# A change to a kernel

A Trainium2 kernel in raw Bass. Each change is traced through the code before it is run; then its result is given, and at the end why.

## The inputs

From the reference program:

~~~python
kernel_name = 'mk_cond_resid_d2_seqx_r4_5b225a'
~~~

The reference program's inputs, by name, type and shape:

~~~text
x: float32 [2, 1024, 256]
cond_1024: float32 [2, 256]
L0_cond_base_layer: float32 [256, 256]
L0_cond_w1: float32 [256, 256]
L0_cond_b1: float32 [256]
L0_cond_w2: float32 [256, 4096]
L0_cond_b2: float32 [4096]
L0_cond_ln_g: float32 [256]
L0_cond_ln_b: float32 [256]
L1_cond_Wx: float32 [256, 256]
L1_cond_Wh: float32 [256, 256]
L1_cond_b: float32 [256]
~~~

## The kernel

This version passes the check below. Parts that the changes do not touch are left out, as marked.

~~~python
from contextlib import ExitStack
import numpy as np
import concourse.bass as bass
from concourse import mybir
F32, F16 = mybir.dt.float32, mybir.dt.float16
ACT, ALU = mybir.ActivationFunctionType, mybir.AluOpType
P = 128
NB = 2
T = 1024
D = 256
NM = D // P
RANK = 8
COLS = NM * NB
BLOCK = 32
HALF = BLOCK // 2
NBLOCK = T // BLOCK
SCALE = 256.0
LN_EPS = 1e-5
A, B = 0, 1
def cond_recurrence(nc, x, cond, base, w1, b1, w2, b2, ln_g, ln_b, wx, wh, b, out):
    ctx = ExitStack()
    with ctx:
        def sb(name, shape, dt=F32):
            return ctx.enter_context(nc.sbuf_tensor(name, shape, dt))
        def pb(name, shape, dt=F32):
            return ctx.enter_context(nc.psum_tensor(name, shape, dt))
        def sem(name):
            return ctx.enter_context(nc.semaphore(name))
        ident = sb("ident", [P, P])
        ident16 = sb("ident16", [P, P], F16)
        wh_f = sb("wh_f", [P, NM, D])
# ... lines 32 to 35 left out
        wh_s = sb("wh_s", [P, 2, NM, D], F16)
# ... lines 37 to 61 left out
        ab_t = sb("ab_t", [NB * 4 * RANK, 4, P], F16)
        xa_s = sb("xa_s", [NB * 4 * RANK, 2, NB, BLOCK], F16)
        x_in = sb("x_in", [P, P])
        x_f = sb("x_f", [P, BLOCK, NM, NB])
        x_s = sb("x_s", [P, 2, NM, NB, BLOCK], F16)
        y_new = sb("y_new", [P, BLOCK, NM, NB])
        y_cur = sb("y_cur", [P, BLOCK, NM, NB])
        y_s = sb("y_s", [P, 2, BLOCK, NM, NB], F16)
        h_f = sb("h_f", [P, BLOCK, COLS])
        h_pre = sb("h_pre", [P, 2, NM, NB], F16)
        h_rnd = sb("h_rnd", [P, 2, NM, NB], F16)
        h_lo = sb("h_lo", [P, 2, NM, NB], F16)
        o_sum = sb("o_sum", [P, HALF * COLS])
        o_row = sb("o_row", [HALF * COLS, P])
        acc = [pb(f"acc{par}", [P, 512]) for par in range(2)]
        pre = [pb(f"pre{half}", [P, NM, 512]) for half in range(2)]
        p_w = pb("p_w", [P, 512])
        p_f = pb("p_f", [P, 512])
        s_cond, s_vec, s_w1, s_b2, s_base = sem("s_cond"), sem("s_vec"), sem("s_w1"), sem("s_b2"), sem("s_base")
        s_w2 = [sem(f"s_w2_{n}") for n in range(4 * NM)]
        s_wh, s_wx, s_b, s_bw = sem("s_wh"), sem("s_wx"), sem("s_b"), sem("s_bw")
        s_ident = sem("s_ident")
        s_ones = sem("s_ones")
        s_hi = sem("s_hi")
        s_split = sem("s_split")
        s_bparts = sem("s_bparts")
        s_var = sem("s_var")
# ... lines 89 to 106 left out
        s_xahi = sem("s_xahi")
        s_xas = sem("s_xas")
        s_layhi = sem("s_layhi")
        s_layer = sem("s_layer")
        s_link = sem("s_link")
# ... lines 112 to 114 left out
        s_hrnd = [sem("s_hrndA"), sem("s_hrndB")]
        s_hf = [sem("s_hfA"), sem("s_hfB")]
        s_hlo = [sem("s_hloA"), sem("s_hloB")]
        s_hkeep = [sem("s_hkeepA"), sem("s_hkeepB")]
        s_fill = sem("s_fill")
        s_b2turn, s_b2seed = sem("s_b2turn"), sem("s_b2seed")
        s_xhi0, s_yhi0, s_ylo0, s_yrest = sem("s_xhi0"), sem("s_yhi0"), sem("s_ylo0"), sem("s_yrest")
        s_zero = sem("s_zero")
        s_laysum, s_mark, s_basein = sem("s_laysum"), sem("s_mark"), sem("s_basein")
        s_seed = [sem("s_seed0"), sem("s_seed1")]
        s_xload = sem("s_xload")
        s_xfree = sem("s_xfree")
        s_xturn = sem("s_xturn")
        s_xsplit = sem("s_xsplit")
        s_ymm = sem("s_ymm")
        s_ysplit = sem("s_ysplit")
        s_osum = sem("s_osum")
        s_oturn = sem("s_oturn")
        s_orow = sem("s_orow")
        s_store = sem("s_store")
        s_ofree = sem("s_ofree")
        s_own = sem("s_own")
        W2_PIECES = [(q, k) for q in range(4) for k in range(NM)]
        W2_PARTS = [(q, k, 0, P) for q, k in W2_PIECES[:-1]] + [(3, 1, 0, P // 2), (3, 1, P // 2, P)]
        def columns(q, d0=0, d1=P):
            return slice((q * P + d0) * RANK, (q * P + d1) * RANK)
        x_rows = x.rearrange("b t (m p) -> t m b p", p=P)
        out_rows = out.rearrange("b t (m p) -> t m b p", p=P)
        cols = lambda ap: ap.rearrange("p t m b -> p (t m b)")
        def take(eng, s, n):
            eng.wait_ge(s, n)
            eng.sem_clear(s)
        PARTS = [(0, 0), (1, 0), (0, 1), (1, 1)]
        LAYER = [(bb, mo, ki, pw, px) for bb in range(NB) for mo in range(NM) for ki in range(NM) for pw, px in PARTS]
        PRODUCTS = [(mo, None, 0, 0) for mo in range(NM)] + [(mo, ki, pw, py) for mo in range(NM) for ki in range(NM)
                                                             for pw, py in PARTS]
        INPUT = sorted(PRODUCTS, key=lambda product: product[0])
        TILES = [(mo, ki) for mo in range(NM) for ki in range(NM)]
        LAYER_SHARE = (0, 8, 13, 18, 25, 32)
        FILL, FIRST_FILL, LAYERS, SEED = 2, 6, 8, 10
        def z_cols(half, u):
            at = (half * (HALF // 2) + u // 2) * COLS
            return slice(at, at + COLS)
        block = ctx.enter_context(nc.Block())
        @block.sync
        def _(sync):
            def load_w2(n):
                q, k = W2_PIECES[n]
                sync.dma_start(w2_f[:, k, columns(q)], w2[k * P:(k + 1) * P, columns(q)]).then_inc(s_w2[n], 16)
            sync.dma_start(cond_r[:, :], cond).then_inc(s_cond, 16)
            sync.dma_start(vec_r[2 * NM:3 * NM, :], b1.rearrange("(m p) -> m p", p=P)).then_inc(s_vec, 16)
            sync.dma_start(b2_q[:, :], b2.rearrange("(q n) -> q n", q=4)).then_inc(s_b2, 16)
            load_w2(0)
            sync.dma_start(w1_f[:, :, :], w1.rearrange("(k p) n -> p k n", p=P)).then_inc(s_w1, 16)
            for n in range(1, len(W2_PIECES)):
                load_w2(n)
                if n == 3:
                    sync.dma_start(x_in[:, :], x_rows[0:BLOCK]).then_inc(s_xload, 16)
            sync.dma_start(base_f[:, :, :], base.rearrange("(k p) n -> p k n", p=P)).then_inc(s_base, 16)
            sync.dma_start(wh_f[:, :, :], wh.rearrange("(k p) n -> p k n", p=P)).then_inc(s_wh, 16)
            sync.dma_start(wx_f[:, :, :], wx.rearrange("(k p) n -> p k n", p=P)).then_inc(s_wx, 16)
            sync.wait_ge(s_xfree, 1)
            sync.dma_start(x_in[:, :], x_rows[BLOCK:2 * BLOCK]).then_inc(s_xload, 16)
            sync.sem_inc(s_ofree, 1)
            def store(q, t0, more=True):
                sync.wait_ge(s_orow, q + 1)
                sync.dma_start(out_rows[t0], o_row[:, :]).then_inc(s_store, 16)
                sync.wait_ge(s_store, (q + 1) * 16)
                if more:
                    sync.sem_inc(s_ofree, 1)
            with sync.Fori(0, NBLOCK - 2) as i:
                sync.wait_ge(s_xfree, i + 2)
                sync.dma_start(x_in[:, :], x_rows[bass.ds((i + 2) * BLOCK, BLOCK)]).then_inc(s_xload, 16)
                for half in range(2):
                    store(i * 2 + half, bass.ds(i * BLOCK + half * HALF, HALF))
            for q in range(2 * (NBLOCK - 2), 2 * NBLOCK):
                store(q, slice(q * HALF, (q + 1) * HALF), more=q < 2 * NBLOCK - 1)
        @block.gpsimd
        def _(pool):
            nc.gpsimd.memset(ident[:, :], 0.0).then_inc(s_ident, 1)
            nc.gpsimd.memset(ident16[:, :], 0.0).then_inc(s_ident, 1)
            nc.gpsimd.memset(ones[:, :], 1.0).then_inc(s_ones, 1)
            nc.gpsimd.memset(b_w[:, :], 0.0).then_inc(s_ones, 1)
            nc.gpsimd.memset(ab_st[:, :, :, :, :], 0.0).then_inc(s_ones, 1)
            pool.wait_ge(s_ident, 2)
            for e in (ident, ident16):
                nc.gpsimd.affine_select(out=e[:, :], in_=e[:, :], compare_op=ALU.not_equal, fill=1.0,
                                        base=0, pattern=[[-1, P]], channel_multiplier=1).then_inc(s_ident, 1)
            pool.dma_start(b_row[:, :], b.rearrange("(a n) -> a n", a=1)).then_inc(s_b, 16)
            def step(n, ins):
                ins.then_inc(s_bparts, 1)
                pool.wait_ge(s_bparts, n)
            pool.wait_ge(s_b, 16)
            step(1, nc.gpsimd.tensor_scalar(b_row[:, :], b_row[:, :], SCALE, None, ALU.mult))
            step(2, nc.gpsimd.tensor_copy(b_parts[:, 0, :], b_row[:, :]))
            step(3, nc.gpsimd.tensor_sub(b_rest[:, :], b_row[:, :], b_parts[:, 0, :]))
            step(4, nc.gpsimd.tensor_copy(b_parts[:, 1, :], b_rest[:, :]))
            step(5, nc.gpsimd.tensor_sub(b_parts[:, 2, :], b_rest[:, :], b_parts[:, 1, :]))
            pool.wait_ge(s_ones, 2)
            pool.dma_start(b_w[0:3, :], b_parts[0:1, :, :]).then_inc(s_bw, 16)
        @block.tensor
        def _(pe):
            turned = [0]
            def turn_x():
                turned[0] += 1
                pe.wait_ge(s_xload, 16 * turned[0])
                nc.tensor.transpose(p_w[:, 0:P], x_in[:, :], ident[:, :]).then_inc(s_xturn, 1)
            def turn_out(last=False):
                pe.wait_ge(s_osum, 1)
                if not last:
                    pe.sem_clear(s_osum)
                nc.tensor.transpose(p_w[0:HALF * COLS, 0:P], o_sum[:, :], ident[:, :]).then_inc(s_oturn, 1)
            def layer_products(todo):
                py = p_w[:, P:2 * P].rearrange("p (m b t) -> p m b t", m=NM, b=NB)
                for bb, mo, ki, pw, px in todo:
                    last = nc.tensor.matmul(py[:, mo, bb, :], lay_s[:, pw, bb, ki, mo * P:(mo + 1) * P],
                                            x_s[:, px, ki, bb, :], start=(bb, mo, ki, pw, px) == LAYER[0],
                                            stop=True, skip_group_check=True)
                return last
            def input_products(half, todo):
                t = slice(half * HALF, (half + 1) * HALF)
                for mo, ki, pw, py in todo:
                    dst = pre[half][:, mo, 0:HALF * NB]
                    out_channels = slice(mo * P, (mo + 1) * P)
                    if ki is None:
                        last = nc.tensor.matmul(dst, b_w[:, out_channels], ones[:, :], start=True, stop=True,
                                                skip_group_check=True)
                    else:
                        last = nc.tensor.matmul(dst, wx_s[:, pw, ki, out_channels], y_s[:, py, t, ki, :],
                                                start=False, stop=True, skip_group_check=True)
                return last
            def share(todo, n, k):
                return todo[k * n:(k + 1) * n]
            def state_products(todo, h):
                for pw, mo, ki in todo:
                    last = nc.tensor.matmul(pre[A][:, mo, 0:NB], wh_s[:, pw, ki, mo * P:(mo + 1) * P], h[:, 0, ki, :],
                                            start=False, stop=True, skip_group_check=True)
                return last
            def clear_states(half):
                pe.sem_clear(s_hpre[half])
                pe.sem_clear(s_hrnd[half])
            def chain_step(half, u, last=False):
                par = u % 2
                full = acc[par][:, z_cols(half, u)].rearrange("p (m b) -> p m b", b=NB)
                def onto(dst, pw, mo, ki, h):
                    return nc.tensor.matmul(dst, wh_s[:, pw, ki, mo * P:(mo + 1) * P], h[:, par, ki, :],
                                            start=False, stop=True, skip_group_check=True)
                for ki in range(NM):
                    pe.wait_ge(s_hpre[half], NM * u + ki + 1)
                    for mo in range(NM):
                        for pw in range(2):
                            onto(full[:, mo, :], pw, mo, ki, h_pre)
                if not last:
                    pe.wait_ge(s_hrnd[half], u + 1)
                    for mo in range(NM):
                        for ki in range(NM):
                            done = onto(pre[half][:, mo, u * NB:(u + 1) * NB], 0, mo, ki, h_rnd)
                        done.then_inc(s_presum[half], 1)
                pe.wait_ge(s_hlo[half], u + 1)
                for mo, ki in TILES:
                    done = onto(full[:, mo, :], 0, mo, ki, h_lo)
                done.then_inc(s_sum[half], 1)
            def half_steps(half, first=False, last=False):
                for u in range(1 if first else 0, HALF):
                    if SEED <= u < SEED + 2 and not (last and half == B):
                        take(pe, s_seed[u % 2], 1)
                    if first and u < 3:
                        pe.wait_ge(s_seed[u % 2], 1)
                    chain_step(half, u, last=last and half == B and u == HALF - 1)
                    if first and 3 <= u < 5:
                        pe.sem_clear(s_seed[u % 2])
                    if u == 1 and not first:
                        turn_out()
                    fill = u - (FIRST_FILL if first else FILL)
                    if 0 <= fill < 3 and not (last and half == B):
                        if fill == 0 and half == B:
                            take(pe, s_ysplit, 1)
                        if first and fill == 0:
                            pe.wait_ge(s_layer, 2 * NB)
                            pe.wait_ge(s_yrest, 1)
                        filled = input_products(1 - half, share(INPUT, 6, fill))
                        if fill == 2:
                            filled.then_inc(s_fill, 1)
                    if u == 6 and not first:
                        clear_states(1 - half)
                    if u == 7 and not first:
                        pe.sem_clear(s_hlo[1 - half])
                    if half == A and not last:
                        if u == 5:
                            turn_x()
                        if u == LAYERS + 1:
                            take(pe, s_xsplit, 1)
                        if LAYERS < u <= LAYERS + 5:
                            begin, end = LAYER_SHARE[u - LAYERS - 1:u - LAYERS + 1]
                            product = layer_products(LAYER[begin:end])
                        if u == LAYERS + 5:
                            product.then_inc(s_ymm, 1)
# ... lines 312 to 325 left out
            pe.wait_ge(s_vec, 48)
            nc.tensor.transpose(p_w[:, 64:64 + 3 * NM], vec_r[:, :], ident[0:3 * NM, 0:3 * NM]).then_inc(s_turn0, 1)
            pe.wait_ge(s_norm, 1)
            for k in range(NM):
# ... lines 330 to 333 left out
            nc.tensor.matmul(acc[0][:, 64:64 + P], ident16[:, :], zeros[:, 0:P],
                             start=True, stop=True, skip_group_check=True).then_inc(s_b2turn, 1)
            for k in range(NM):
                marked = nc.tensor.matmul(pre[B][:, 1, k * D:(k + 1) * D], ident16[:, :], zeros, start=k == 0,
# ... lines 338 to 359 left out
            def turn_ab(side, bank):
                for k in range(NM):
                    q = 2 * side + k
                    done = nc.tensor.matmul(pre[A][0:NB * 4 * RANK, bank, k * P:(k + 1) * P],
                                            ab_st[:, q].rearrange("p b s r -> p (b s r)"), ident16[:, :],
                                            start=k == 0, stop=True, skip_group_check=True)
                done.then_inc(s_abt, 1)
# ... lines 367 to 378 left out
            for bb in range(NB):
                rows = slice(bb * 4 * RANK, (bb + 1) * 4 * RANK)
                for ki in range(NM):
                    for px in range(2):
                        xa = nc.tensor.matmul(acc[1][rows, bb * BLOCK:(bb + 1) * BLOCK],
                                              ab_st[:, ki, bb].rearrange("p s r -> p (s r)"), x_s[:, px, ki, bb, :],
                                              start=ki + px == 0, stop=True, skip_group_check=True)
            xa.then_inc(s_xa, 1)
            turn_ab(0, 1)
            pe.sem_clear(s_xsplit)
            pe.wait_ge(s_abts, 1)
            pe.wait_ge(s_xas, 1)
            for mo in range(NM):
                for px in range(2):
                    product = nc.tensor.matmul(py[:, mo, :], ab_t[:, 2 + mo, :],
                                               xa_s[:, px, :, :].rearrange("p b t -> p (b t)"),
                                               start=False, stop=True, skip_group_check=True)
            product.then_inc(s_ymm, 1)
            for par in range(2):
                nc.tensor.matmul(acc[par][:, 0:HALF * COLS], ident16[:, :], ident16[:, 0:HALF * COLS], start=True,
                                 stop=True, skip_group_check=True)
            pe.wait_ge(s_abts, 2)
            pe.wait_ge(s_bw, 16)
            input_products(A, [product for product in INPUT if product[1] is None])
            pe.wait_ge(s_hi, 2)
            pe.wait_ge(s_hpre[A], NM)
            state_products([(0, mo, ki) for mo, ki in TILES], h_pre)
            pe.wait_ge(s_hlo[A], 1)
            state_products([(0, mo, ki) for mo, ki in TILES], h_lo)
            pe.wait_ge(s_split, 3)
            state_products([(1, mo, 0) for mo in range(NM)], h_pre)
            pe.wait_ge(s_yhi0, 1)
            input_products(A, [product for product in INPUT if product[1] is not None and product[3] == 0])
            pe.wait_ge(s_ylo0, 1)
            input_products(A, [product for product in INPUT if product[1] is not None and product[3] == 1])
            pe.wait_ge(s_split, 4)
            for mo in range(NM):
                state_products([(1, mo, 1)], h_pre).then_inc(s_presum[A], 1)
            pe.wait_ge(s_basein, 1)
            for bb in range(NB):
                rows = slice(bb * 4 * RANK, (bb + 1) * 4 * RANK)
                for k in range(NM):
                    product = nc.tensor.matmul(pre[B][:, bb, k * D:(k + 1) * D], ab_t[rows, k, :],
                                               ab_t[rows, 2:4, :].rearrange("p k d -> p (k d)"), start=False,
                                               stop=True, skip_group_check=True)
                product.then_inc(s_laysum, 1)
            half_steps(A, first=True)
            for _ in range(NBLOCK - 2):
                half_steps(B)
                half_steps(A)
            half_steps(B)
            half_steps(A, last=True)
            half_steps(B, last=True)
            turn_out(last=True)
        @block.scalar
        def _(act):
            def give_pre(n, m, src, func, scale):
                nc.scalar.activation(h_pre[:, n % 2, m, :], src, func, scale=scale).then_inc(s_hpre[(n // HALF) % 2], 1)
            def give_h(n, src, func, scale, rounded=True, final=False):
                half = (n // HALF) % 2
                if not final:
                    nc.scalar.activation(p_f[:, 0:COLS], src, func, scale=scale).then_inc(s_hf[half], 1)
                if rounded:
                    nc.scalar.activation(h_rnd[:, n % 2].rearrange("p m b -> p (m b)"), src, func,
                                         scale=scale).then_inc(s_hrnd[half], 1)
                nc.scalar.activation(h_f[:, (n - 1) % BLOCK, :], src, func, scale=scale).then_inc(s_hkeep[half], 1)
            def layer_high(bb, k):
                act.wait_ge(s_laysum, bb + 1)
                nc.scalar.copy(lay_s[:, 0, bb, k, :], pre[B][:, bb, k * D:(k + 1) * D]).then_inc(s_layhi, 1)
            def first_step():
                act.wait_ge(s_seed[0], 1)
                for m in range(NM):
                    give_pre(1, m, pre[A][:, m, 0:NB], ACT.Tanh, 1.0 / SCALE)
                src = pre[A][:, :, 0:NB]
                nc.scalar.activation(p_f[:, 0:COLS].rearrange("p (m b) -> p m b", b=NB), src, ACT.Tanh,
                                     scale=1.0 / SCALE).then_inc(s_hf[A], 1)
                nc.scalar.activation(h_f[:, 0, :].rearrange("p (m b) -> p m b", b=NB), src, ACT.Tanh,
                                     scale=1.0 / SCALE).then_inc(s_hkeep[A], 1)
                nc.scalar.activation(h_rnd[:, 1], src, ACT.Tanh, scale=1.0 / SCALE).then_inc(s_hrnd[A], 1)
            def half_block(half, first=False, last=False):
                for u in range(1 if first else 0, HALF):
                    final = last and u == HALF - 1
                    n = half * HALF + u + 1
                    if not final:
                        for m in range(NM):
                            act.wait_ge(s_presum[half], NM * u + m + 1)
                            give_pre(n, m, pre[half][:, m, u * NB:(u + 1) * NB], ACT.Tanh, 1.0 / SCALE)
                    act.wait_ge(s_sum[half], u if first else u + 1)
                    give_h(n, acc[u % 2][:, z_cols(half, u)], ACT.Tanh, 1.0 / SCALE,
                           rounded=not (last and u >= HALF - 2), final=final)
                    if u == 1 and not first:
                        act.sem_clear(s_presum[1 - half])
                        act.sem_clear(s_sum[1 - half])
                    if first and u < NM * NB:
                        layer_high(u // NM, u % NM)
                    if first and u == 6:
                        act.wait_ge(s_yrest, 1)
                        nc.scalar.copy(y_cur[:, :, :, :].rearrange("p t m b -> p (t m b)"),
                                       y_new[:, :, :, :].rearrange("p t m b -> p (t m b)"))
            for n, v in enumerate((ln_g, ln_b)):
                act.dma_start(vec_r[n * NM:(n + 1) * NM, :], v.rearrange("(m p) -> m p", p=P)).then_inc(s_vec, 16)
            act.wait_ge(s_var, 1)
            nc.scalar.activation(rstd[:, 1:2], veps[:, :], ACT.Sqrt).then_inc(s_sqrt, 1)
            nc.scalar.activation(warm[:, :], veps[:, :], ACT.Gelu)
            def w2_high(n):
                q, k, d0, d1 = W2_PARTS[n]
                part = columns(q, d0, d1)
                act.wait_ge(s_w2[min(n, len(W2_PIECES) - 1)], 16)
                nc.scalar.copy(w2_s[:, 0, k, part], w2_f[:, k, part]).then_inc(s_w2hi, 1)
            w2_high(0)
            act.wait_ge(s_hmm, 1)
            act.wait_ge(s_vecc, 1)
            for m in range(NM):
                for dst in (hid_s[:, m, 0, :], hid[:, m, :]):
                    last = nc.scalar.activation(dst, p_w[:, 256 + m * NB:256 + (m + 1) * NB], ACT.Gelu, bias=vec_c[:, 2, m:m + 1])
            last.then_inc(s_hidhi, 1)
            def high(dst, src, s):
                act.wait_ge(s, 16)
                nc.scalar.activation(dst[:, 0].rearrange("p k n -> p (k n)"),
                                     src[:, :, :].rearrange("p k n -> p (k n)"), ACT.Copy,
                                     scale=SCALE).then_inc(s_hi, 1)
            for n in range(1, len(W2_PARTS)):
                w2_high(n)
                if n == 5:
                    act.wait_ge(s_xturn, 1)
                    nc.scalar.copy(cols(x_f[:, :, :, :]), p_w[:, 0:P]).then_inc(s_xfree, 1)
                    nc.scalar.copy(x_s[:, 0], p_w[:, 0:P].rearrange("p (t m b) -> p m b t", m=NM, b=NB)).then_inc(s_xhi0, 1)
            act.wait_ge(s_base, 16)
            nc.scalar.copy(base_s[:, 0].rearrange("p k n -> p (k n)"),
                           base_f[:, :, :].rearrange("p k n -> p (k n)")).then_inc(s_basehi, 1)
            act.wait_ge(s_condc, 1)
            for m in range(NM):
                give_pre(0, m, cond_c[:, m * NB:(m + 1) * NB], ACT.Copy, 1.0)
            give_h(0, cond_c[:, :], ACT.Copy, 1.0)
            high(wx_s, wx_f, s_wx)
            high(wh_s, wh_f, s_wh)
            act.wait_ge(s_mark, 1)
            for bb in range(NB):
                placed = nc.scalar.copy(pre[B][:, bb, :], base_f[:, :, :].rearrange("p k n -> p (k n)"))
            placed.then_inc(s_basein, 1)
            for n, side in enumerate((1, 0)):
                act.wait_ge(s_abt, n + 1)
                nc.scalar.copy(ab_t[:, 2 * side:2 * side + 2, :].rearrange("p q d -> p (q d)"),
                               pre[A][0:NB * 4 * RANK, n, 0:NM * P]).then_inc(s_abts, 1)
            first_step()
            layer_high(0, 0)
            half_block(A, first=True)
            for _ in range(NBLOCK - 2):
                half_block(B)
                half_block(A)
            half_block(B)
            half_block(A)
            half_block(B, last=True)
        @block.vector
        def _(dve):
            px = p_w[:, 0:P].rearrange("p (t m b) -> p m b t", m=NM, b=NB)
            turned = [1]
            def keep_x():
                turned[0] += 1
                dve.wait_ge(s_xturn, turned[0])
                nc.vector.tensor_copy(cols(x_f[:, :, :, :]), p_w[:, 0:P]).then_inc(s_xfree, 1)
            def split_x_high():
                nc.vector.tensor_copy(x_s[:, 0], px).then_inc(s_own, 1)
            def split_x_low():
                dve.wait_ge(s_own, 1)
                nc.vector.tensor_sub(x_s[:, 1], px, x_s[:, 0]).then_inc(s_xsplit, 1)
            def finish_y():
                take(dve, s_ymm, 1)
                py = p_w[:, P:2 * P].rearrange("p (m b t) -> p t m b", m=NM, b=NB)
                nc.vector.scalar_tensor_tensor(y_new[:, :, :, :], x_f[:, :, :, :], 2.0, py,
                                               ALU.mult, ALU.add).then_inc(s_own, 1)
            def split_y_high():
                dve.wait_ge(s_own, 2)
                nc.vector.tensor_copy(cols(y_s[:, 0]), cols(y_new[:, :, :, :])).then_inc(s_own, 1)
            def split_y_low():
                take(dve, s_own, 3)
                nc.vector.tensor_sub(cols(y_s[:, 1]), cols(y_new[:, :, :, :]), cols(y_s[:, 0])).then_inc(s_ysplit, 1)
            def keep_y():
                nc.vector.tensor_copy(cols(y_cur[:, :, :, :]), cols(y_new[:, :, :, :])).then_inc(s_own, 1)
                take(dve, s_own, 1)
            def sum_out(half):
                steps = slice(half * HALF, (half + 1) * HALF)
                nc.vector.tensor_add(o_sum[:, :], cols(y_cur[:, steps]),
                                     h_f[:, steps, :].rearrange("p t c -> p (t c)")).then_inc(s_osum, 1)
            def row_out(last=False):
                dve.wait_ge(s_oturn, 1)
                dve.wait_ge(s_ofree, 1)
                if not last:
                    dve.sem_clear(s_oturn)
                    dve.sem_clear(s_ofree)
                nc.vector.tensor_copy(o_row[:, :], p_w[0:HALF * COLS, 0:P]).then_inc(s_orow, 1)
            def seed(half, par):
                early = pre[half][:, :, 0:HALF * NB].rearrange("p m (t q b) -> p t q m b", q=2, b=NB)[:, :, par]
                at = half * (HALF // 2) * COLS
                full = acc[par][:, at:at + (HALF // 2) * COLS].rearrange("p (t m b) -> p t m b", m=NM, b=NB)
                nc.vector.tensor_copy(full, early).then_inc(s_seed[par], 1)
            def chain_step(half, u):
                par = u % 2
                dve.wait_ge(s_hf[half], u + 1)
                nc.vector.tensor_sub(h_lo[:, par].rearrange("p m b -> p (m b)"), p_f[:, 0:COLS],
                                     h_pre[:, par].rearrange("p m b -> p (m b)")).then_inc(s_hlo[half], 1)
            def layer_low(bb, k):
                dve.wait_ge(s_layhi, NM * (bb + 1))
                nc.vector.tensor_sub(lay_s[:, 1, bb, k, :], pre[B][:, bb, k * D:(k + 1) * D],
                                     lay_s[:, 0, bb, k, :]).then_inc(s_layer, 1)
            def half_steps(half, first=False, last=False):
                for u in range(1 if first else 0, HALF):
                    chain_step(half, u)
                    if first and u == 1:
                        y_high0(B)
                        dve.wait_ge(s_yhi0, 2)
                        y_low0(B, s_yrest)
                    if first and 2 <= u < 2 + 2 * NB:
                        layer_low((u - 2) // NM, (u - 2) % NM)
                    if not first:
                        if u == 0:
                            dve.wait_ge(s_hkeep[half], 1)
                            sum_out(1 - half)
                        if u == 1:
                            dve.sem_clear(s_hf[1 - half])
                            dve.sem_clear(s_hkeep[1 - half])
                        if u == 2 and half == A:
                            keep_y()
                        if u == 3:
                            row_out()
                    if SEED - 1 <= u < SEED + 1 and not (last and half == B):
                        if u == SEED - 1:
                            take(dve, s_fill, 1)
                        dve.wait_ge(s_hkeep[half], u + 1)
                        seed(1 - half, (u - 1) % 2)
                    if half == B and not last and u == 0:
                        split_y_low()
                    if half == B or last:
                        continue
                    if u == 6:
                        keep_x()
                    if u == 7:
                        split_x_high()
                    if u == LAYERS:
                        split_x_low()
                    if u == LAYERS + 6:
                        finish_y()
                    if u == LAYERS + 7:
                        split_y_high()
            def y_new0(half):
                t = slice(half * HALF, (half + 1) * HALF)
                py = p_w[:, P:2 * P].rearrange("p (m b t) -> p t m b", m=NM, b=NB)
                return nc.vector.scalar_tensor_tensor(y_new[:, t], x_f[:, t], 2.0, py[:, t], ALU.mult, ALU.add)
            def y_high0(half):
                t = slice(half * HALF, (half + 1) * HALF)
                nc.vector.tensor_copy(cols(y_s[:, 0, t]), cols(y_new[:, t])).then_inc(s_yhi0, 1)
            def y_low0(half, done):
                t = slice(half * HALF, (half + 1) * HALF)
                nc.vector.tensor_sub(cols(y_s[:, 1, t]), cols(y_new[:, t]), cols(y_s[:, 0, t])).then_inc(done, 1)
            count = [0]
            def linked(ins):
                count[0] += 1
                ins.then_inc(s_link, 1)
                dve.wait_ge(s_link, count[0])
            nc.vector.memset(acc[1][0:NB * 4 * RANK, 0:NB * BLOCK], 0.0).then_inc(s_zero, 1)
            dve.wait_ge(s_cond, 16)
            linked(nc.vector.bn_stats(stats[:, :], cond_r[:, :]))
# ... lines 641 to 648 left out
            nc.vector.tensor_scalar(cond_n[:, :], cond_r[:, :], mv[:, 0:1], rstd[:, 0:1],
                                    ALU.subtract, ALU.mult).then_inc(s_norm, 1)
            dve.wait_ge(s_turn0, 1)
            nc.vector.tensor_copy(cond_c[:, :], p_w[:, 0:COLS]).then_inc(s_condc, 1)
            nc.vector.tensor_copy(vec_c[:, :, :].rearrange("p v m -> p (v m)"),
                                  p_w[:, 64:64 + 3 * NM]).then_inc(s_vecc, 1)
            dve.wait_ge(s_vecc, 1)
            dve.wait_ge(s_turn0, 2)
# ... lines 657 to 660 left out
            def w2_low(n):
                q, k, d0, d1 = W2_PARTS[n]
                part = columns(q, d0, d1)
                dve.wait_ge(s_w2hi, n + 1)
                nc.vector.tensor_sub(w2_s[:, 1, k, part], w2_f[:, k, part], w2_s[:, 0, k, part]).then_inc(s_w2lo, 1)
            dve.wait_ge(s_b2turn, 1)
            pab = acc[0][:, 64:64 + 4 * RANK * 2 * NB].rearrange("p (c s b) -> p s b c", s=2, b=NB)
            b2_c = acc[1][:, 64:64 + 4 * RANK].rearrange("p (r q) -> p q r", q=4)
            for bb in range(NB):
                seeded = nc.vector.tensor_copy(pab[:, 1, bb].rearrange("p (q r) -> p q r", r=RANK), b2_c)
# ... lines 671 to 673 left out
            nc.vector.tensor_sub(hid_s[:, :, 1, :], hid[:, :, :], hid_s[:, :, 0, :]).then_inc(s_hid, 1)
            def low(dst, src, k, n):
                dve.wait_ge(s_hi, n)
                nc.vector.scalar_tensor_tensor(dst[:, 1, k, :], src[:, k, :], SCALE, dst[:, 0, k, :],
                                               ALU.mult, ALU.subtract).then_inc(s_split, 1)
            for n in range(1, len(W2_PARTS)):
                w2_low(n)
                if n == 5:
                    dve.wait_ge(s_xhi0, 1)
                    nc.vector.tensor_sub(x_s[:, 1], px, x_s[:, 0]).then_inc(s_xsplit, 1)
            dve.wait_ge(s_basehi, 1)
            nc.vector.tensor_sub(base_s[:, 1].rearrange("p k n -> p (k n)"), base_f[:, :, :].rearrange("p k n -> p (k n)"),
                                 base_s[:, 0].rearrange("p k n -> p (k n)")).then_inc(s_baselo, 1)
            chain_step(A, 0)
            low(wx_s, wx_f, 0, 1)
            dve.wait_ge(s_abcol, 1)
            for bb in range(NB):
                last = nc.vector.tensor_reduce(ab_f[:, :, bb, :], pab[:, :, bb].rearrange("p s (q r) -> p q r s", r=RANK),
                                               mybir.AxisListType.X, ALU.add)
            linked(last)
            for side, hi, lo in ((1, slice(0, 4, 2), slice(1, 4, 2)), (0, slice(0, 2), slice(2, 4))):
                q = slice(2 * side, 2 * side + 2)
                st = ab_st[:, q].rearrange("p q b s r -> p (q b) s r")
                full = ab_f[:, q].rearrange("p q b r -> p (q b) r").unsqueeze(2).broadcast_to([P, 2 * NB, 2, RANK])
                linked(nc.vector.tensor_copy(st[:, :, hi, :], full))
                nc.vector.tensor_sub(st[:, :, lo, :], full, st[:, :, hi, :]).then_inc(s_abst, 1)
            low(wx_s, wx_f, 1, 1)
            dve.wait_ge(s_xa, 1)
            xa = acc[1][0:NB * 4 * RANK, 0:NB * BLOCK].rearrange("p (b t) -> p b t", b=NB)
            linked(nc.vector.tensor_copy(xa_s[:, 0], xa))
            nc.vector.tensor_sub(xa_s[:, 1], xa, xa_s[:, 0]).then_inc(s_xas, 1)
            low(wh_s, wh_f, 0, 2)
            dve.wait_ge(s_ymm, 1)
            linked(y_new0(A))
            y_high0(A)
            dve.wait_ge(s_yhi0, 1)
            y_low0(A, s_ylo0)
            low(wh_s, wh_f, 1, 2)
            y_new0(B).then_inc(s_link, 1)
            dve.sem_clear(s_ymm)
            dve.wait_ge(s_presum[A], NM)
            for par in (1, 0):
                seed(A, par)
            dve.wait_ge(s_link, count[0] + 1)
            half_steps(A, first=True)
            for _ in range(NBLOCK - 2):
                half_steps(B)
                half_steps(A)
            half_steps(B)
            half_steps(A, last=True)
            half_steps(B, last=True)
            dve.wait_ge(s_hkeep[A], 1)
            sum_out(B)
            row_out(last=True)
def kernel(x, cond_1024, L0_cond_base_layer, L0_cond_w1, L0_cond_b1, L0_cond_w2, L0_cond_b2, L0_cond_ln_g,
           L0_cond_ln_b, L1_cond_Wx, L1_cond_Wh, L1_cond_b):
    import concourse.bacc as bacc
    from concourse.bass_utils import run_bass_kernel_spmd
    ins = dict(x=x, cond=cond_1024, base=L0_cond_base_layer, w1=L0_cond_w1, b1=L0_cond_b1, w2=L0_cond_w2,
               b2=L0_cond_b2, ln_g=L0_cond_ln_g, ln_b=L0_cond_ln_b, wx=L1_cond_Wx, wh=L1_cond_Wh, b=L1_cond_b)
    nc = bacc.Bacc("TRN2", target_bir_lowering=False, num_devices=1)
    arrays, args = {}, {}
    for name, a in ins.items():
        a = np.ascontiguousarray(a)
        arrays[f"{name}_dram"] = a
        args[name] = nc.dram_tensor(f"{name}_dram", a.shape, mybir.dt.from_np(a.dtype), kind="ExternalInput").ap()
    args["out"] = nc.dram_tensor("out_dram", (NB, T, D), F32, kind="ExternalOutput").ap()
    cond_recurrence(nc, **args)
    r = run_bass_kernel_spmd(nc, [arrays], core_ids=[0])
    return r.results[0]["out_dram"]
~~~

## The check

Each version is built for the chip and then run in the instruction-level simulator with its race detector on. The run must end, and the outputs must be finite and agree with the reference within bounds. A version can fail by a data race, a semaphore race, a deadlock, NaN or inf, wrong values, a read of memory that it has not written, or a refusal by the build. The simulator fills memory that was never written with NaN and refuses most reads of bytes that still belong to an earlier tile.

## Change 1, to the kernel above

~~~diff
--- before.py
+++ after.py
@@ -73,6 +73,7 @@
         h_lo = sb("h_lo", [P, 2, NM, NB], F16)
         o_sum = sb("o_sum", [P, HALF * COLS])
         o_row = sb("o_row", [HALF * COLS, P])
+        o_last = sb("o_last", [COLS, P])
         acc = [pb(f"acc{par}", [P, 512]) for par in range(2)]
         pre = [pb(f"pre{half}", [P, NM, 512]) for half in range(2)]
         p_w = pb("p_w", [P, 512])
@@ -132,6 +133,7 @@
         s_oturn = sem("s_oturn")
         s_orow = sem("s_orow")
         s_store = sem("s_store")
+        s_olast, s_end = sem("s_olast"), sem("s_end")
         s_ofree = sem("s_ofree")
         s_own = sem("s_own")
         W2_PIECES = [(q, k) for q in range(4) for k in range(NM)]
@@ -151,6 +153,7 @@
         INPUT = sorted(PRODUCTS, key=lambda product: product[0])
         TILES = [(mo, ki) for mo in range(NM) for ki in range(NM)]
         LAYER_SHARE = (0, 8, 13, 18, 25, 32)
+        MOST = (HALF - 1) * COLS
         FILL, FIRST_FILL, LAYERS, SEED = 2, 6, 8, 10
         def z_cols(half, u):
             at = (half * (HALF // 2) + u // 2) * COLS
@@ -176,19 +179,21 @@
             sync.wait_ge(s_xfree, 1)
             sync.dma_start(x_in[:, :], x_rows[BLOCK:2 * BLOCK]).then_inc(s_xload, 16)
             sync.sem_inc(s_ofree, 1)
-            def store(q, t0, more=True):
+            def store(q, t0):
                 sync.wait_ge(s_orow, q + 1)
                 sync.dma_start(out_rows[t0], o_row[:, :]).then_inc(s_store, 16)
                 sync.wait_ge(s_store, (q + 1) * 16)
-                if more:
-                    sync.sem_inc(s_ofree, 1)
+                sync.sem_inc(s_ofree, 1)
             with sync.Fori(0, NBLOCK - 2) as i:
                 sync.wait_ge(s_xfree, i + 2)
                 sync.dma_start(x_in[:, :], x_rows[bass.ds((i + 2) * BLOCK, BLOCK)]).then_inc(s_xload, 16)
                 for half in range(2):
                     store(i * 2 + half, bass.ds(i * BLOCK + half * HALF, HALF))
-            for q in range(2 * (NBLOCK - 2), 2 * NBLOCK):
-                store(q, slice(q * HALF, (q + 1) * HALF), more=q < 2 * NBLOCK - 1)
+            for q in range(2 * (NBLOCK - 2), 2 * NBLOCK - 1):
+                store(q, slice(q * HALF, (q + 1) * HALF))
+            sync.wait_ge(s_orow, 2 * NBLOCK)
+            sync.dma_start(out_rows[T - HALF:T - 1], o_row[0:MOST, :]).then_inc(s_store, 16)
+            sync.wait_ge(s_store, 2 * NBLOCK * 16)
         @block.gpsimd
         def _(pool):
             nc.gpsimd.memset(ident[:, :], 0.0).then_inc(s_ident, 1)
@@ -219,11 +224,14 @@
                 turned[0] += 1
                 pe.wait_ge(s_xload, 16 * turned[0])
                 nc.tensor.transpose(p_w[:, 0:P], x_in[:, :], ident[:, :]).then_inc(s_xturn, 1)
-            def turn_out(last=False):
+            def turn_out():
+                take(pe, s_osum, 1)
+                nc.tensor.transpose(p_w[0:HALF * COLS, 0:P], o_sum[:, :], ident[:, :]).then_inc(s_oturn, 1)
+            def turn_last():
                 pe.wait_ge(s_osum, 1)
-                if not last:
-                    pe.sem_clear(s_osum)
-                nc.tensor.transpose(p_w[0:HALF * COLS, 0:P], o_sum[:, :], ident[:, :]).then_inc(s_oturn, 1)
+                nc.tensor.transpose(p_w[0:MOST, 0:P], o_sum[:, 0:MOST], ident[:, :]).then_inc(s_oturn, 1)
+                pe.wait_ge(s_osum, 2)
+                nc.tensor.transpose(pre[A][0:COLS, 0, 0:P], o_sum[:, MOST:MOST + COLS], ident[:, :]).then_inc(s_oturn, 1)
             def layer_products(todo):
                 py = p_w[:, P:2 * P].rearrange("p (m b t) -> p m b t", m=NM, b=NB)
                 for bb, mo, ki, pw, px in todo:
@@ -387,9 +395,11 @@
             turn_ab(0, 1)
             pe.sem_clear(s_xsplit)
             pe.wait_ge(s_abts, 1)
-            pe.wait_ge(s_xas, 1)
-            for mo in range(NM):
-                for px in range(2):
+            pe.wait_ge(s_xahi, 1)
+            for px in range(2):
+                if px == 1:
+                    pe.wait_ge(s_xas, 1)
+                for mo in range(NM):
                     product = nc.tensor.matmul(py[:, mo, :], ab_t[:, 2 + mo, :],
                                                xa_s[:, px, :, :].rearrange("p b t -> p (b t)"),
                                                start=False, stop=True, skip_group_check=True)
@@ -405,13 +415,12 @@
             state_products([(0, mo, ki) for mo, ki in TILES], h_pre)
             pe.wait_ge(s_hlo[A], 1)
             state_products([(0, mo, ki) for mo, ki in TILES], h_lo)
-            pe.wait_ge(s_split, 3)
+            pe.wait_ge(s_split, 4)
             state_products([(1, mo, 0) for mo in range(NM)], h_pre)
             pe.wait_ge(s_yhi0, 1)
             input_products(A, [product for product in INPUT if product[1] is not None and product[3] == 0])
             pe.wait_ge(s_ylo0, 1)
             input_products(A, [product for product in INPUT if product[1] is not None and product[3] == 1])
-            pe.wait_ge(s_split, 4)
             for mo in range(NM):
                 state_products([(1, mo, 1)], h_pre).then_inc(s_presum[A], 1)
             pe.wait_ge(s_basein, 1)
@@ -429,7 +438,7 @@
             half_steps(B)
             half_steps(A, last=True)
             half_steps(B, last=True)
-            turn_out(last=True)
+            turn_last()
         @block.scalar
         def _(act):
             def give_pre(n, m, src, func, scale):
@@ -446,15 +455,16 @@
                 act.wait_ge(s_laysum, bb + 1)
                 nc.scalar.copy(lay_s[:, 0, bb, k, :], pre[B][:, bb, k * D:(k + 1) * D]).then_inc(s_layhi, 1)
             def first_step():
-                act.wait_ge(s_seed[0], 1)
+                act.wait_ge(s_seed[1], 1)
                 for m in range(NM):
                     give_pre(1, m, pre[A][:, m, 0:NB], ACT.Tanh, 1.0 / SCALE)
                 src = pre[A][:, :, 0:NB]
                 nc.scalar.activation(p_f[:, 0:COLS].rearrange("p (m b) -> p m b", b=NB), src, ACT.Tanh,
                                      scale=1.0 / SCALE).then_inc(s_hf[A], 1)
-                nc.scalar.activation(h_f[:, 0, :].rearrange("p (m b) -> p m b", b=NB), src, ACT.Tanh,
+                nc.scalar.activation(h_rnd[:, 1], src, ACT.Tanh, scale=1.0 / SCALE).then_inc(s_hrnd[A], 1)
+                act.wait_ge(s_seed[0], 1)
+                nc.scalar.activation(h_f[:, 0, :], acc[0][:, z_cols(A, 0)], ACT.Tanh,
                                      scale=1.0 / SCALE).then_inc(s_hkeep[A], 1)
-                nc.scalar.activation(h_rnd[:, 1], src, ACT.Tanh, scale=1.0 / SCALE).then_inc(s_hrnd[A], 1)
             def half_block(half, first=False, last=False):
                 for u in range(1 if first else 0, HALF):
                     final = last and u == HALF - 1
@@ -499,7 +509,7 @@
                                      scale=SCALE).then_inc(s_hi, 1)
             for n in range(1, len(W2_PARTS)):
                 w2_high(n)
-                if n == 5:
+                if n == 3:
                     act.wait_ge(s_xturn, 1)
                     nc.scalar.copy(cols(x_f[:, :, :, :]), p_w[:, 0:P]).then_inc(s_xfree, 1)
                     nc.scalar.copy(x_s[:, 0], p_w[:, 0:P].rearrange("p (t m b) -> p m b t", m=NM, b=NB)).then_inc(s_xhi0, 1)
@@ -529,6 +539,9 @@
             half_block(B)
             half_block(A)
             half_block(B, last=True)
+            act.wait_ge(s_olast, 1)
+            act.dma_start(out_rows[T - 1:T], o_last[:, :]).then_inc(s_end, 16)
+            act.wait_ge(s_end, 16)
         @block.vector
         def _(dve):
             px = p_w[:, 0:P].rearrange("p (t m b) -> p m b t", m=NM, b=NB)
@@ -560,12 +573,9 @@
                 steps = slice(half * HALF, (half + 1) * HALF)
                 nc.vector.tensor_add(o_sum[:, :], cols(y_cur[:, steps]),
                                      h_f[:, steps, :].rearrange("p t c -> p (t c)")).then_inc(s_osum, 1)
-            def row_out(last=False):
-                dve.wait_ge(s_oturn, 1)
-                dve.wait_ge(s_ofree, 1)
-                if not last:
-                    dve.sem_clear(s_oturn)
-                    dve.sem_clear(s_ofree)
+            def row_out():
+                take(dve, s_oturn, 1)
+                take(dve, s_ofree, 1)
                 nc.vector.tensor_copy(o_row[:, :], p_w[0:HALF * COLS, 0:P]).then_inc(s_orow, 1)
             def seed(half, par):
                 early = pre[half][:, :, 0:HALF * NB].rearrange("p m (t q b) -> p t q m b", q=2, b=NB)[:, :, par]
@@ -585,6 +595,9 @@
                 for u in range(1 if first else 0, HALF):
                     chain_step(half, u)
                     if first and u == 1:
+                        dve.wait_ge(s_hkeep[A], 1)
+                        dve.wait_ge(s_hrnd[A], 2)
+                        seed(A, 0)
                         y_high0(B)
                         dve.wait_ge(s_yhi0, 2)
                         y_low0(B, s_yrest)
@@ -620,10 +633,10 @@
                         finish_y()
                     if u == LAYERS + 7:
                         split_y_high()
-            def y_new0(half):
+            def y_to(dst, half):
                 t = slice(half * HALF, (half + 1) * HALF)
                 py = p_w[:, P:2 * P].rearrange("p (m b t) -> p t m b", m=NM, b=NB)
-                return nc.vector.scalar_tensor_tensor(y_new[:, t], x_f[:, t], 2.0, py[:, t], ALU.mult, ALU.add)
+                return nc.vector.scalar_tensor_tensor(dst[:, t], x_f[:, t], 2.0, py[:, t], ALU.mult, ALU.add)
             def y_high0(half):
                 t = slice(half * HALF, (half + 1) * HALF)
                 nc.vector.tensor_copy(cols(y_s[:, 0, t]), cols(y_new[:, t])).then_inc(s_yhi0, 1)
@@ -678,7 +691,7 @@
                                                ALU.mult, ALU.subtract).then_inc(s_split, 1)
             for n in range(1, len(W2_PARTS)):
                 w2_low(n)
-                if n == 5:
+                if n == 3:
                     dve.wait_ge(s_xhi0, 1)
                     nc.vector.tensor_sub(x_s[:, 1], px, x_s[:, 0]).then_inc(s_xsplit, 1)
             dve.wait_ge(s_basehi, 1)
@@ -700,20 +713,20 @@
             low(wx_s, wx_f, 1, 1)
             dve.wait_ge(s_xa, 1)
             xa = acc[1][0:NB * 4 * RANK, 0:NB * BLOCK].rearrange("p (b t) -> p b t", b=NB)
-            linked(nc.vector.tensor_copy(xa_s[:, 0], xa))
+            nc.vector.tensor_copy(xa_s[:, 0], xa).then_inc(s_xahi, 1)
+            dve.wait_ge(s_xahi, 1)
             nc.vector.tensor_sub(xa_s[:, 1], xa, xa_s[:, 0]).then_inc(s_xas, 1)
             low(wh_s, wh_f, 0, 2)
+            low(wh_s, wh_f, 1, 2)
             dve.wait_ge(s_ymm, 1)
-            linked(y_new0(A))
-            y_high0(A)
+            y_to(y_s[:, 0], A).then_inc(s_yhi0, 1)
+            linked(y_to(y_new, A))
             dve.wait_ge(s_yhi0, 1)
             y_low0(A, s_ylo0)
-            low(wh_s, wh_f, 1, 2)
-            y_new0(B).then_inc(s_link, 1)
+            y_to(y_new, B).then_inc(s_link, 1)
             dve.sem_clear(s_ymm)
             dve.wait_ge(s_presum[A], NM)
-            for par in (1, 0):
-                seed(A, par)
+            seed(A, 1)
             dve.wait_ge(s_link, count[0] + 1)
             half_steps(A, first=True)
             for _ in range(NBLOCK - 2):
@@ -722,9 +735,17 @@
             half_steps(B)
             half_steps(A, last=True)
             half_steps(B, last=True)
+            dve.wait_ge(s_hkeep[B], HALF)
+            nc.vector.tensor_add(o_sum[:, 0:MOST], cols(y_cur[:, HALF:BLOCK - 1]),
+                                 h_f[:, HALF:BLOCK - 1, :].rearrange("p t c -> p (t c)")).then_inc(s_osum, 1)
             dve.wait_ge(s_hkeep[A], 1)
-            sum_out(B)
-            row_out(last=True)
+            nc.vector.tensor_add(o_sum[:, MOST:MOST + COLS], cols(y_cur[:, BLOCK - 1:BLOCK]),
+                                 h_f[:, BLOCK - 1, :]).then_inc(s_osum, 1)
+            dve.wait_ge(s_oturn, 1)
+            dve.wait_ge(s_ofree, 1)
+            nc.vector.tensor_copy(o_row[0:MOST, :], p_w[0:MOST, 0:P]).then_inc(s_orow, 1)
+            dve.wait_ge(s_oturn, 2)
+            nc.vector.tensor_copy(o_last[:, :], pre[A][0:COLS, 0, 0:P]).then_inc(s_olast, 1)
 def kernel(x, cond_1024, L0_cond_base_layer, L0_cond_w1, L0_cond_b1, L0_cond_w2, L0_cond_b2, L0_cond_ln_g,
            L0_cond_ln_b, L1_cond_Wx, L1_cond_Wh, L1_cond_b):
     import concourse.bacc as bacc
~~~

### Trace

1. The hunks, in diff order.
 - New SBUF `o_last` [4, 128], new semaphores `s_olast` and `s_end`, and `MOST = 60`.
 - Sync: `store` always increments `s_ofree`. The loop ends one store early, and the last store sends 60 rows of `o_row`.
 - PE: `turn_out` takes `s_osum`. `turn_last` transposes 60 columns to `p_w`, then 4 columns to `pre[A]` bank 0.
 - PE: the xa product loop is px-outer, with waits on `s_xahi` and `s_xas`.
 - PE: `s_split` 4 is waited once, earlier.
 - ACT: `first_step` waits `s_seed[1]` first, emits `h_rnd` before `h_f`, and reads `acc[0]` for `h_f` after `s_seed[0]`.
 - ACT and DVE: the x split moves from n == 5 to n == 3. ACT issues the final row DMA.
 - DVE: `row_out` uses takes, and `seed(A, 0)` moves into `half_steps` at u = 1.
 - DVE: `y_to` writes `y_s` directly, `low(wh_s, wh_f, 1, 2)` moves earlier, and there are two tail sums and two tail copies.

2. Output tail, shapes. `out_rows[T - HALF:T - 1]` is 15·2·2 = 60 rows, which matches `o_row[0:MOST, :]`. `out_rows[T - 1:T]` is 4 rows, which matches `o_last`. The 60-column transpose gives 60 output partitions, and the second gives 4 from a full 128-partition input. Engine and memory are legal: the PE writes PSUM, DVE copies PSUM to SBUF, and ACT issues the DMA.

3. Tail semaphores. Does `s_hkeep[B]` reach 16? It counts n = 16..31: n = 16 comes from the last step of half A and 31 from u = 14 of the final B, so 16 increments. Its clear came in half A at u == 1. `s_hkeep[A]` was cleared in B at u == 1, and n = 32 brings it to 1. `s_osum` goes 1, 2 with no clear. `s_oturn` goes 1, 2, and the last `row_out` took the earlier value before the first tail sum. `s_ofree` for the final copy comes from store q = 62, and `s_orow` then reaches 64 = `2 * NBLOCK`. The tail closes.

4. `pre[A]` bank 0 in `turn_last`: the last half B uses `pre[B]`, and fills and seeds are barred by `last and half == B`. The last reads of `pre[A]` precede those steps through the chain. No conflict there.

5. xa products. `nc.vector.tensor_copy(xa_s[:, 0], xa).then_inc(s_xahi, 1)` precedes the PE's px = 0 pair, and `s_xas` precedes px = 1. The sums use `start=False`, so reordering is harmless. Printed lines show no other user of `s_xahi`. `count` in `linked` drops by one consistently, since both use `count[0]`.

6. `s_split`: the increments run wx 0, wx 1, wh 0, wh 1, giving 4. DVE does `low(wh_s, wh_f, 1, 2)` before waiting `s_ymm`. It needs only `s_hi` 2 from ACT, which does not depend on that PE wait. No cycle.

7. y split. `y_to(y_s[:, 0], A)` raises `s_yhi0` to 1, `linked(y_to(y_new, A))` waits its own write, and `y_low0` reads both. `y_high0(B)` makes 2, and `y_new` B is guarded by `s_link` at `count[0] + 1`. Ordered.

8. n == 3. ACT now waits `s_xturn` before w2 part 4. Whether the PE reaches its first `turn_x` before needing part 4 lies in left-out lines. The load of `x_in` is queued after w2 piece 3, so the data side is available. Nothing printed shows a cycle.

9. `first_step` and the moved seed, semaphore values. `give_h(0, ...)` leaves `s_hf[A]`, `s_hrnd[A]` and `s_hkeep[A]` at 1. `first_step`, after `s_seed[1]` = 1, emits `s_hpre` 3 and 4, `s_hf` 2 and `s_hrnd` 2, then waits `s_seed[0]`. DVE at u = 1 does `chain_step(A, 1)` on `s_hf` 2, waits `s_hkeep` 1 (already met) and `s_hrnd` 2, then runs `seed(A, 0)`. That seed needs nothing from ACT after `s_hrnd` 2, so there is no deadlock. The seed's `acc[0]` column 0 equals the finished `pre[A]` column for step 0, so `h_f` is right.

10. Who else touches `pre[A]` at that moment? `seed(A, 0)` reads `pre[half][:, :, 0:HALF * NB]` at even u: columns 0:2, 4:6, and so on, of both banks and all partitions. ACT's reads are over by `s_hrnd` 2. The PE at u = 1 waits only `s_seed[1]`, does its `h_pre` products on `acc[1]` after `s_hpre` 3 and 4, then runs `pe.wait_ge(s_hrnd[half], u + 1)`, which is also 2. It then issues `onto(pre[half][:, mo, u * NB:(u + 1) * NB], 0, mo, ki, h_rnd)`, writing columns 2:4 of the same two banks. Bytes differ, since the PE's columns are odd u, but bank and quadrants are the same.

11. Is there an edge between the two? The PE's next wait, `s_hlo[A]` 2, comes after those four matmuls, and is raised by DVE's `chain_step(A, 1)` before the seed. `s_seed[0]` is waited by the PE only at u = 2. DVE waits `s_presum[A]` at NM only before the loop, and that is for step 0. So one increment, `s_hrnd` 2, releases both the matmul writes and the DVE read, and nothing orders them. The Trainium skill's PSUM page says a TensorE write with a VectorE read in one bank × quadrant collides, even at disjoint columns.

12. Was this covered before the change? Both seeds ran before `half_steps`, ACT's `first_step` waited `s_seed[0]`, the later of the two, and the PE's `s_hrnd` 2 came after that. The edge went through ACT. Now ACT waits only `s_seed[1]` before `h_rnd`, so the edge is gone for par 0.

13. `acc[0]`: ACT's read for `h_f` follows `s_seed[0]`. The PE's write to `acc[0]` at u = 2 waits `s_hpre` 5, issued by ACT after that read. Meanwhile the PE at u = 1 writes `acc[1]`. These banks close.

14. Weighing. The tail, the y split and the xa order close; the n == 3 move rests on left-out lines. The unordered pair on the `pre[A]` banks is present on every schedule, and both sides start from the same increment, so overlap in time is likely. The expected first failure is a PSUM bank conflict between `seed(A, 0)` and the PE's step 1 `h_rnd` products.

Verdict before the run: it fails with a data race (chance of passing: 14 in 100).

### Result

The version failed with a data race.

~~~text
PsumBankConflict: PSUM bank conflict (core 0): PE WRITE(pre0) and the earlier DVE READ(pre0) both use PSUM bank 2, partitions 0-31, and nothing orders them: the earlier instruction is DVE instruction #47 and engine PE is only synchronized with DVE instructions through #45.
Prior Instruction I-32304 : DVE TensorCopy wait:S[s_hrndA]>=2 out=[dt.float32@acc0_set:[[512, 128], [1, 32]]] in=[dt.float32@pre0_set:[[1024, 128], [4, 8], [512, 2], [1, 2]]]  update:S[s_seed0]++1
Current Instruction I-439 :  PE Matmult wait:S[s_hrndA]>=2 out=[dt.float32@pre0_set+2:[[1024, 128], [1, 2]]] in=[dt.float16@h_rnd_set+4:[[8, 128], [1, 2]], dt.float16@wh_s_set:[[1024, 128], [1, 128]]] start_tensor_calc=False stop_tensor_calc=True tile_size=(128, 128) tile_position=(0, 0) 
~~~

## Trying a fix

Steps 10 to 12 found this fault. The message's DVE read, instruction #47, is `seed(A, 0)`; its PE write at `pre0_set+2` is the `h_rnd` product of step 1. Both wait `s_hrndA` >= 2 in PSUM bank 2. A repair must hold only those products for `s_seed[0]`, leaving ACT's earlier start intact.

~~~diff
--- before.py
+++ after.py
@@ -262,5 +262,5 @@
                 pe.sem_clear(s_hpre[half])
                 pe.sem_clear(s_hrnd[half])
-            def chain_step(half, u, last=False):
+            def chain_step(half, u, last=False, seeding=False):
                 par = u % 2
                 full = acc[par][:, z_cols(half, u)].rearrange("p (m b) -> p m b", b=NB)
@@ -275,4 +275,6 @@
                 if not last:
                     pe.wait_ge(s_hrnd[half], u + 1)
+                    if seeding:
+                        pe.wait_ge(s_seed[0], 1)
                     for mo in range(NM):
                         for ki in range(NM):
@@ -289,5 +291,5 @@
                     if first and u < 3:
                         pe.wait_ge(s_seed[u % 2], 1)
-                    chain_step(half, u, last=last and half == B and u == HALF - 1)
+                    chain_step(half, u, last=last and half == B and u == HALF - 1, seeding=first and u == 1)
                     if first and 3 <= u < 5:
                         pe.sem_clear(s_seed[u % 2])
~~~

`s_seed[0]` rises when the seed's read is complete, so every later PE write to `pre[A]` follows it, in both banks. The seed needs only ACT's increments and no PE result of step 1, so no cycle arises. The PE still clears `s_seed[0]` only after u = 4, so the count stays valid. The risk left is a fault hidden later, mainly in the new output tail, whose counts appear to close. Chance of passing: 85 in 100.

The patched version passed the check.

The pass confirms that the added wait orders seed and matmuls in the simulator; the patched version was not run on a chip. It cures the fault and keeps the change's earlier ACT start. "must hold only those products" is too narrow: the PE queue is in order, so step 1's `h_lo` products wait as well. Given up is their overlap with `seed(A, 0)`. The later wait on `s_seed[0]` at u = 2 is now redundant.

## Why change 1 failed

The deciding rule, from the Trainium skill's PSUM page, goes by bank and 32-partition quadrant, so disjoint columns do not help. Before the change, ACT waited for the later of the two seeds before it produced any output that releases the PE's step 1.

On a chip the output could be wrong: the page measures TensorE writes against VectorE reads in one bank and quadrant as `PSUM_COLLISION`, with mostly wrong data read. Whether these short accesses overlap on hardware was not tested.

The trace in hindsight. The forecast of the trace was right, by the right cause. Steps 10 to 12 decided it.

Step 8 rested on left-out lines for the first x transpose. The patched version keeps the n == 3 move, the tail and the early `s_split` wait, so those doubts are settled for the simulator only.

To carry over. When a PSUM read is moved later to start a dependent engine sooner, check whether the semaphore it now waits on also releases another engine's access, such as a matmul's write, to the same bank and quadrant, even at other columns, and whether the dropped wait was the only edge between them.
